# A change to a kernel

A Trainium2 kernel in raw Bass. Each change is traced through the code before it is run; then its result is given, and at the end why.

## The inputs

From the reference program:

~~~python
kernel_name = 'mk_vit_tower_cls_d1_tok_img1024_r4_911b40'
~~~

The reference program's inputs, by name, type and shape:

~~~text
x: float32 [32, 3, 256, 256]
cls_tok: float32 [1, 1, 256]
L0_tok_scharr: float32 [2, 1, 3, 3]
L0_attn_W1: float32 [256, 1024]
L0_attn_b1: float32 [1024]
L0_attn_W2: float32 [256, 256]
L0_attn_b2: float32 [256]
L0_attn_gamma: float32 [256]
L0_attn_beta: float32 [256]
L0_ffn_r1_w: float32 [128, 262]
L0_ffn_r1_b: float32 [128]
L0_ffn_r2_w: float32 [32, 128]
L0_ffn_w_up: float32 [32, 1024, 256]
L0_ffn_w_down: float32 [32, 256, 512]
L0_ffn_a_up: float32 [16, 256, 256]
L0_ffn_a_down: float32 [16, 256, 128]
~~~

## The kernel

This version passes the check below. Parts that the changes do not touch are left out, as marked.

~~~python
from contextlib import ExitStack
import numpy as np
import concourse.bass as bass
from concourse import mybir
P = 128
C3 = 3
D = 256
R = 256
S = R + 1
H = 16
DH = D // H
NE = 32
HID = 128
NST = 8
INTER = 512
AINTER = 128
# ... lines 17 to 28 left out
CI = 0
# ... lines 30 to 95 left out
def build(nc, x, cls_rows, w1, b1uv, b1qk, w2, b2, gb, taps, r1w, r1s, r1m, r1b, r2w, wexp, consts, out,
# ... lines 97 to 104 left out
    with ctx:
        names = set()
        def sb(name, shape, dt=f32):
            return ctx.enter_context(nc.sbuf_tensor(name, shape, dt))
        def sem(name):
            assert name not in names
            names.add(name)
            return ctx.enter_context(nc.semaphore(name))
# ... lines 113 to 118 left out
        ident = cst[:, CI:CI + 128]
# ... lines 120 to 128 left out
        def s0(name, shape, dt=f32):
            return early.enter_context(nc.sbuf_tensor(name, shape, dt))
        at = s0("at", [P, 4, 4, 2, AW])
        qd = [s0(f"qd{i}", [P, 2, 2, 2, D], f32r) for i in range(2)]
        kd = [s0(f"kd{i}", [P, 2, 2, D], f32r) for i in range(2)]
        s0("gap0", [P, 14560 - 14400])
        dup = s0("dup", [P, 2, 2, D])
        qn = s0("qn", [P, 2, D])
        kn = s0("kn", [P, 2, D])
        w1s = s0("w1s", [P, 2, 2, 1024], f32r)
        xb = s0("xb", [P, 2, C3, D])
        g = s0("g", [P, 2, D])
        edge = s0("edge", [P, 2, 2, D])
        xn = s0("xn", [P, 2, D])
        xt = s0("xt", [P, 2, 2, D], f32r)
        uvp = s0("uvp", [P, 2, 512])
        b1uv_sb = s0("b1uv_sb", [P, 512])
        clf = s0("clf", [P, R])
        pre = s0("pre", [P, R])
# ... lines 148 to 154 left out
        tail_r.enter_context(nc.sbuf_tensor("gap1", [P, 22752 + 5 * D], f32))
# ... lines 156 to 168 left out
        def s1(name, shape, dt=f32):
            return ph1.enter_context(nc.sbuf_tensor(name, shape, dt))
# ... lines 171 to 194 left out
        ps_av = [ctx.enter_context(nc.psum_tensor(f"ps_av{i}", [P, 512], f32)) for i in range(2)]
        ps_f = [ctx.enter_context(nc.psum_tensor(f"ps_f{i}", [P, 512], f32)) for i in range(2)]
        def wait(eng, s, value):
            if isinstance(value, int) and value <= 0:
                return
            eng.wait_ge(s, value)
        def mm3(o, lhs, rhs, first, last):
            lh, ll = lhs
            rh, rl = rhs
            nc.tensor.matmul(o, lh, rh, start=first, stop=False)
            nc.tensor.matmul(o, ll, rh, start=False, stop=False)
            return nc.tensor.matmul(o, lh, rl, start=False, stop=last)
        x_loaded, gray_a, gray_sum, gray_out = (sem(n) for n in ("x_loaded", "gray_a", "gray_sum", "gray_out"))
        halo_loaded = [sem(f"halo_loaded{i}") for i in range(2)]
# ... lines 209 to 222 left out
        def gray_red(act, m):
            act.wait_ge(x_loaded, 32 * (m + 1))
            wait(act, gray_out, 16 * m)
            nc.scalar.activation(g[:, :, :], xb[:, :, 0, :], mybir.ActivationFunctionType.Copy,
# ... lines 227 to 252 left out
        base_loaded, loaded, zeroed, filled, zero_set = (sem(n) for n in ("base_loaded", "loaded", "zeroed", "filled", "zero_set"))
        su_dve, su_act, su_pool, su_pe = sem("su_dve"), sem("su_act"), sem("su_pool"), sem("su_pe")
# ... lines 255 to 274 left out
        conv_done, abs_done, h0_done, h0b_done = (sem(n) for n in ("conv_done", "abs_done", "h0_done", "h0b_done"))
        stat_a, ve_a, rs_a, xn_done, xt_ps, xt_hi, xt_done = (sem(n) for n in ("stat_a", "ve_a", "rs_a", "xn_done", "xt_ps", "xt_hi", "xt_done"))
        q_dup, q_hi, q_ready, k_dup, k_hi, k_ready = (sem(n) for n in ("q_dup", "q_hi", "q_ready", "k_dup", "k_hi", "k_ready"))
        qk_ps, qk_act, uv_ps, uv_sum, uv_act = (sem(n) for n in ("qk_ps", "qk_act", "uv_ps", "uv_sum", "uv_act"))
        cls_ps, cls_act, cls_ready, scores, attn, av_ps, av_out = (sem(n) for n in ("cls_ps", "cls_act", "cls_ready", "scores", "attn", "av_ps", "av_out"))
        clt_ps, clt_out = sem("clt_ps"), sem("clt_out")
        cls_kept, avt_ps, y_done = (sem(n) for n in ("cls_kept", "avt_ps", "y_done"))
        stat_z, ve_z, rs_z, z_done, zt_ps, zt_hi, zt_done, w2_ps, h2_done, h2_out = (sem(n) for n in ("stat_z", "ve_z", "rs_z", "z_done", "zt_ps", "zt_hi", "zt_done", "w2_ps", "h2_done", "h2_out"))
        stat_h, ve_h, rs_h, xf_done, xf_out, axf_done = (sem(n) for n in ("stat_h", "ve_h", "rs_h", "xf_done", "xf_out", "axf_done"))
        ratio_a, ratio, sq_root, st_raw, st_hi, st_done, st_ps, xft_ps, xft_hi, xft_done, stt_done, r1_ps, pre_done = (sem(n) for n in ("ratio_a", "ratio", "sq_root", "st_raw", "st_hi", "st_done", "st_ps", "xft_ps", "xft_hi", "xft_done", "stt_done", "r1_ps", "pre_done"))
# ... lines 285 to 297 left out
        bnk, mvk, vek, rsk, sqk = (region(K1 + 232 + 8 * k, [P, w]) for k, w in enumerate((6, 2, 1, 1, 2)))
# ... lines 299 to 330 left out
        hid_load = [sem(f"hid_load{c}") for c in range(4)]
        hid_act, lg_ps, dlog_done, exp_done, den_done, nrm_done = (sem(n) for n in ("hid_act", "lg_ps", "dlog_done", "exp_done", "den_done", "nrm_done"))
# ... lines 333 to 335 left out
        ct_dve, ct_pe, ct_act, ct_pool, ct_xt, ct_st, cls_out, fr_dve, pre_late = (sem(n) for n in (
# ... lines 337 to 339 left out
        pre_out = sem("pre_out")
        bna, bnz, bnh = (sem(n) for n in ("bna", "bnz", "bnh"))
# ... lines 342 to 350 left out
        READ = {"B0": (xt_done, 1, 1), "E": (cls_act, 1, 1), "D0": (y_done, 2, 1), "D1": (y_done, 2, 2),
                "A0": (abs_done, 2, 1), "G0": (pre_done, 1, 1), "B1": (qk_act, 2, 1), "D2": (zt_done, 1, 1),
                "B2": (qk_act, 2, 2), "A1": (abs_done, 2, 2), "D3": (h2_done, 1, 1),
                "B3": (uv_sum, 2, 1), "B4": (uv_sum, 2, 2), "F0": (xft_done, 1, 1)}
# ... lines 355 to 371 left out
        def _(pe):
# ... lines 373 to 381 left out
            def transposes(n, unit, src, ready, value, done):
                pe.wait_ge(ready, value)
                bank_free(pe, n, unit)
                for hf in range(2):
                    for kt in range(2):
                        last = nc.tensor.transpose(bank(unit)[:, kt * 256 + hf * 128:kt * 256 + hf * 128 + 128],
                                                   src[:, hf, kt * 128:kt * 128 + 128], ident)
                last.then_inc(done, 1)
            def proj_qk(n, m, kind, unit):
# ... lines 391 to 393 left out
                for a in range(2):
                    col = 512 + 256 * kind + 128 * a
                    for kt in range(2):
                        last = mm3(bank(unit)[:, 256 * a:256 * a + 256],
                                   (w1s[:, 0, kt, col:col + 128], w1s[:, 1, kt, col:col + 128]),
                                   (xt[:, 0, kt, :], xt[:, 1, kt, :]), kt == 0, kt == 1)
                last.then_inc(qk_ps, 1)
            def proj_uv(n, m, hf, unit):
# ... lines 402 to 404 left out
                for kt in range(2):
                    last = mm3(bank(unit)[:, :],
# ... lines 407 to 417 left out
            def cls_turn(m):
                pe.wait_ge(cls_act, m + 1)
                wait(pe, av_out, 4 * m)
                mine = ps_av[1][:, 320:448].rearrange("p (c k) -> p k c", k=2)
# ... lines 422 to 437 left out
            def weighted(n, r, m, t):
# ... lines 439 to 443 left out
                o = ps_av[t % 2]
# ... lines 445 to 451 left out
            def back(n, r, d, hf):
# ... lines 453 to 459 left out
                for t in range(4):
                    last = nc.tensor.matmul(bank(u)[:, 128 * t:128 * t + 128], avs[:, t, hf * 128:hf * 128 + 128], ident,
                                            is_transpose=True, start=False, stop=t == 3, skip_group_check=True)
                last.then_inc(avt_ps, 1)
            def stats_turn(n, e):
                pe.wait_ge(st_done, e + 1)
                bank_free(pe, n, "G0")
                for hf in range(2):
                    last = nc.tensor.transpose(bank("G0")[0:96, 256 + 128 * hf:384 + 128 * hf], stw[:, hf, :], ident)
                last.then_inc(st_ps, 1)
            def router_pre(n, e):
# ... lines 471 to 473 left out
                for kt in range(2):
                    mm3(o, (r1ws[:, 0, kt, :], r1ws[:, 1, kt, :]), (xft[:, 0, kt, :], xft[:, 1, kt, :]), kt == 0, False)
                nc.tensor.matmul(o, r1st[:, :], stt[:, :], start=False, stop=True).then_inc(r1_ps, 1)
            def proj_out(n, d):
                pe.wait_ge(zt_done, d + 1)
                bank_free(pe, n, "D3")
                for hf in range(2):
                    for kt in range(2):
                        last = mm3(bank("D3")[:, 256 * hf:256 * hf + 256],
# ... lines 483 to 497 left out
            def logits_turn(c, n):
# ... lines 499 to 501 left out
                for b in range(n // 4):
                    last = nc.tensor.transpose(lg(c)[:, 4 * b:4 * b + 4, :].rearrange("p t e -> p (t e)"), hid[c][:, P * b:P * b + P], ident)
# ... lines 504 to 511 left out
            def class_sums():
                pe.wait_ge(cls_kept, NB)
                for t in range(4):
                    last = nc.tensor.transpose(ps_av[0][B, 128 * t:128 * t + 128], clsav[:, t, :], ident)
                last.then_inc(ct_pe, 1)
            def class_rows_turn(rows, ready):
# ... lines 518 to 520 left out
                for kt in range(2):
                    last = nc.tensor.transpose(ps_av[1][:, 128 * kt:128 * kt + 128], rows[:, kt * 128:kt * 128 + 128], ident)
                last.then_inc(ct_pe, 1)
            def class_out():
                pe.wait_ge(ct_dve, ZT_)
                for kt in range(2):
                    last = mm3(ps_av[0][:, 0:256], (ztk[:, 0, kt, :], ztk[:, 1, kt, :]), (w2s[:, 0, kt, :], w2s[:, 1, kt, :]), kt == 0, kt == 1)
                last.then_inc(ct_pe, 1)
            def class_stats_turn():
                pe.wait_ge(ct_dve, ST_)
                nc.tensor.transpose(ps_av[0][0:96, 256:384], stwk[:, :], ident).then_inc(ct_pe, 1)
            def class_pre():
                pe.wait_ge(ct_xt, 1)
                pe.wait_ge(ct_st, 1)
                o = ps_av[1][:, 256:384]
                for kt in range(2):
                    mm3(o, (r1ws[:, 0, kt, :], r1ws[:, 1, kt, :]), (xftk[:, 0, kt, :], xftk[:, 1, kt, :]), kt == 0, False)
                nc.tensor.matmul(o, r1st[:, :], sttk[:, :], start=False, stop=True).then_inc(ct_pe, 1)
            def class_logits():
                pe.wait_ge(ct_act, 5)
                nc.tensor.matmul(ps_av[0][:, 384:384 + NE], pre_cls[:, :], r2w_sb[:, :], start=True, stop=True).then_inc(ct_pe, 1)
            def class_row_turn():
                pe.wait_ge(su_dve, S_CLSN)
                for kt in range(2):
                    last = nc.tensor.transpose(ps_s[1][:, 0, 0, 128 * kt:128 * kt + 128], clsn[:, 128 * kt:128 * kt + 128], ident)
# ... lines 546 to 554 left out
            def shift_rows():
                pe.wait_ge(su_dve, S_GAIN)
                for kt in range(2):
                    last = nc.tensor.matmul(ps_av[1][:, 0:256], betaf[:, kt, :], w2f[:, kt, :], start=kt == 0, stop=kt == 1)
                last.then_inc(su_pe, 1)
            def class_row_uv():
                for kt in range(2):
                    last = nc.tensor.matmul(ps_av[0][:, :], clst[:, kt, :], w1f[:, kt, 0:512], start=kt == 0, stop=kt == 1)
# ... lines 563 to 667 left out
        def _(act):
            def body(n, r):
# ... lines 670 to 696 left out
                def hi_q():
                    act.wait_ge(q_dup, b + 1)
                    wait(act, scores, 4 * (b - 1))
                    nc.scalar.activation(qd[(r + 1) % 2][:, 0, :, :, :].rearrange("p e t q -> p (e t q)"),
                                         dup[:, :, :, :].rearrange("p e t q -> p (e t q)"), ACT.Copy).then_inc(q_hi, 1)
# ... lines 702 to 708 left out
                def class_column():
                    act.wait_ge(clt_ps, c + 1)
                    wait(act, av_ps, 4 * c)
                    nc.scalar.activation(at[:, :, :, :, R].rearrange("p (e a) j k -> p e a (j k)", a=2),
                                         ps_av[1][:, 320:448].rearrange("p (a e x) -> p e a x", a=2, e=8)[:, 0:2, :, :], ACT.Copy).then_inc(clt_out, 1)
                def stats_hi(e=e):
                    act.wait_ge(st_ps, e + 1)
                    wait(act, r1_ps, e)
                    nc.scalar.activation(stt[:, :], bank("G0")[0:96, 256:512], ACT.Copy).then_inc(st_hi, 1)
                def keep_pre(e=e):
# ... lines 719 to 721 left out
                    nc.scalar.activation(pre[:, :], bank("G0")[:, 0:256], ACT.Copy).then_inc(pre_done, 1)
# ... lines 723 to 731 left out
                def av_copy(t):
# ... lines 733 to 736 left out
                    nc.scalar.activation(avs[:, t, 0:R + 1], ps_av[t % 2][:, 0:R + 1], ACT.Copy).then_inc(av_out, 1)
                def turned_hi(dst, unit, ready, read, free, m, done):
                    act.wait_ge(ready, m + 1)
                    wait(act, read, free)
                    nc.scalar.activation(dst[:, 0, :, :].rearrange("p k t -> p (k t)"), bank(unit)[:, :], ACT.Copy).then_inc(done, 1)
# ... lines 742 to 749 left out
                def class_hi(o, i, ready, _):
                    act.wait_ge(ct_pe, ready)
                    nc.scalar.activation(o, i, ACT.Copy).then_inc(ct_act, 1)
# ... lines 753 to 755 left out
                def class_gelu():
                    act.wait_ge(ct_pe, 6)
                    nc.scalar.activation(pre_cls[:, :], ps_av[1][:, 256:384], ACT.Gelu, bias=r1b_c[:, 0:1]).then_inc(ct_act, 1)
                def logit_rows(c, n):
                    act.wait_ge(lg_ps, WIDE_AT[c])
                    nc.scalar.activation(hid[c][:, 0:n * NE], lg(SPARE_BANK[c]).rearrange("p t e -> p (t e)")[:, 0:n * NE], ACT.Copy).then_inc(hid_act, 1)
# ... lines 762 to 802 left out
                if n == NB:
# ... lines 804 to 812 left out
                    class_hi(ztk[:, 0, :, :].rearrange("p k t -> p (k t)"), ps_av[1][:, 0:256], 2, 1)
# ... lines 814 to 817 left out
                    class_hi(xftk[:, 0, :, :].rearrange("p k t -> p (k t)"), ps_av[1][:, 0:256], 4, 0)
# ... lines 819 to 824 left out
                    class_hi(sttk[:, :], ps_av[0][0:96, 256:384], 5, 0)
# ... lines 826 to 879 left out
        def _(dve):
# ... lines 881 to 901 left out
            def body(n, r):
# ... lines 903 to 1007 left out
                def logit_gaps(c):
                    dve.wait_ge(lg_ps, LOGIT_AT[c])
                    nc.vector.tensor_reduce(top[:, c:NT:4], lg(c), AX.X, ALU.max)
                    if c == 0:
                        dve.wait_ge(ct_pe, 7)
                        nc.vector.tensor_reduce(top[:, NT:NQ], ps_av[0][:, 384:384 + NE], AX.X, ALU.max)
                    flink(nc.vector.memset(spare[:, :], 0.0))
                    last = nc.vector.tensor_tensor(dlog[:, c:NT:4, :], lg(c), wide(top[:, c:NT:4], TI), ALU.subtract)
                    if c == 0:
                        last = nc.vector.tensor_tensor(dlog[:, NT, :], ps_av[0][:, 384:384 + NE], top[:, NT:NQ].to_broadcast([P, NE]), ALU.subtract)
# ... lines 1018 to 1068 left out
                def gains():
                    dve.wait_ge(loaded, LOADED)
                    slink(nc.vector.tensor_copy(w1s[:, 0, :, :], w1f))
                    for kt in range(2):
                        nc.vector.scalar_tensor_tensor(r1f[:, kt, :], r1mf, 1.0 / D, r1f[:, kt, :], ALU.mult, ALU.add)
                        nc.vector.tensor_scalar(betaf[:, kt, :], ident, 0.0, gbf[:, 2 + kt:3 + kt], ALU.mult, ALU.add)
# ... lines 1075 to 1093 left out
                def biases():
                    dve.wait_ge(su_pe, 4)
                    slink(nc.vector.tensor_tensor(bias2[:, :], ps_av[1][:, 0:256], b2f, ALU.add), S_BIAS)
                    nc.vector.tensor_tensor(clsr[:, :], clsf, bias2[:, :], ALU.add)
                def class_values():
                    dve.wait_ge(su_pe, 3)
                    slink(nc.vector.tensor_tensor(uvp[:, 0, :], ps_av[0][:, :], b1uv_sb[:, :], ALU.add), S_UVP)
# ... lines 1101 to 1112 left out
                def class_kept():
# ... lines 1114 to 1117 left out
                    nc.vector.memset(ps_av[0][:, :], 0.0)
                    slink(nc.vector.memset(ps_av[1][:, :], 0.0), S_ALL)
# ... lines 1120 to 1159 left out
                if n == NB:
# ... lines 1161 to 1167 left out
                    link(nc.vector.tensor_tensor(yk[B, :].rearrange("p (c e d) -> p e c d", e=2, d=DH),
                                                 ps_av[0][B, :].rearrange("p (e c x) -> p e c x", e=2, c=8)[:, :, :, 0:DH],
# ... lines 1170 to 1183 left out
                    link(nc.vector.tensor_tensor(ztk[:, 1, :, :].rearrange("p k t -> p (k t)"), ps_av[1][:, 0:256],
# ... lines 1185 to 1189 left out
                    link(nc.vector.tensor_tensor(h2k[B, :], ps_av[0][B, 0:256], clsr[B, :], ALU.add))
# ... lines 1191 to 1201 left out
                    nc.vector.tensor_tensor(xftk[:, 1, :, :].rearrange("p k t -> p (k t)"), ps_av[1][:, 0:256],
# ... lines 1203 to 1231 left out
                    nc.vector.scalar_tensor_tensor(sttk[:, :], sttk[:, :].bitcast(f32), cst[0:96, CM3:CM3 + 1], ps_av[0][0:96, 256:384],
# ... lines 1233 to 1491 left out
        WAU = 2 * 2 * INTER
        WDN = WAU + 2 * 2 * AINTER
        WCOL = WDN + 5 * D
        WMID = WDN // 2
        raw_stack = low
        raw = [raw_stack.enter_context(nc.sbuf_tensor(f"raw{i}", [P, WCOL], f32)) for i in range(2)]
        up_load = [sem("up_load0"), sem("up_load1")]
        down_load = [sem("down_load0"), sem("down_load1")]
        router = ExitStack()
        def s2(name, shape, dt=f32):
            return router.enter_context(nc.sbuf_tensor(name, shape, dt))
# ... lines 1503 to 1552 left out
        banks = [ps_av[0], ps_av[1], ps_f[0], ps_f[1]]
# ... lines 1554 to 1556 left out
        rt_dve, gap_done, meta_ready, clsk_ready, consts_set = (sem(n) for n in ("rt_dve", "gap_done", "meta_ready", "clsk_ready", "consts_set"))
        se_ps, secls_ps, se_act, se_ready, cand_set, counted, totals, cut_set = (sem(n) for n in (
            "se_ps", "secls_ps", "se_act", "se_ready", "cand_set", "counted", "totals", "cut_set"))
        sign_done, x_act, x_dve, sum_ps, off_step, off_set, v_ready, kept_ready, vt_ps, vcls_ps = (sem(n) for n in (
            "sign_done", "x_act", "x_dve", "sum_ps", "off_step", "off_set", "v_ready", "kept_ready", "vt_ps", "vcls_ps"))
        hot_hi, hip_done, hot_done, inv_ps, meta_out = (sem(n) for n in ("hot_hi", "hip_done", "hot_done", "inv_ps", "meta_out"))
        @block.sync
        def _(sp):
            for m in range(2):
                sp.dma_start(raw[m][:, 0:WDN], wexp[m, :, 0:WDN]).then_inc(up_load[m], 16)
            sp.dma_start(raw[0][:, WDN:WCOL], wexp[0, :, WDN:WCOL]).then_inc(down_load[0], 16)
# ... lines 1568 to 1575 left out
        def _(act):
            nc.scalar.activation(gap_e[:, :], gap[:, :], ACT.Exp).then_inc(gap_done, 1)
            act.wait_ge(se_ps, 1)
            for b in range(2, 4):
                last = nc.scalar.activation(se[:, 2 * b:2 * b + 2, 1:S], banks[b][:, :].rearrange("p (j s) -> p j s", j=2), ACT.Copy)
# ... lines 1581 to 1598 left out
            for k in range(2):
                act.wait_ge(hot_hi, k + 1)
                for hf in range(2):
                    o, i = (t[:, 0:NT, 0:H3].rearrange("p (j f c) h -> p f j c h", f=2, c=4)[:, hf] for t in (hi_pt[k], at_hi[k]))
                    nc.scalar.activation(o, i, ACT.Copy, scale=cst[:, CP1 + hf:CP1 + hf + 1])
                nc.scalar.activation(hi_pt[k][:, NT, 0:H3], at_hi[k][:, NT, :], ACT.Copy, scale=0.0).then_inc(hip_done, 1)
# ... lines 1605 to 1615 left out
        def _(pe):
            for i in range(TI):
                last = nc.tensor.transpose(banks[i // 4][:, 128 * (i % 4):128 * (i % 4) + 128],
                                           score_t[:, 4 * i:4 * i + 4, :].rearrange("p c e -> p (c e)"), ident)
# ... lines 1620 to 1631 left out
            for col, w in ((3, CBE), (2, CLE)):
                o = ps_s[1][:, 0, 0, col:col + 1]
# ... lines 1634 to 1636 left out
            for half in range(2):
                pe.wait_ge(v_ready, half + 1)
                for i in range(half * TI // 2, (half + 1) * TI // 2):
                    at_ = S * (i // 2) + 1 + 128 * (i % 2)
                    last = nc.tensor.transpose(tiles(half, 32)[:, (4 * i) % 32:(4 * i) % 32 + 4, :].rearrange("p c e -> p (c e)"),
                                               weighed[:, at_:at_ + 128], ident)
                last.then_inc(vt_ps, 1)
            pe.wait_ge(kept_ready, 1)
            nc.tensor.matmul(ps_av[0][0:NB, 0:NE], clsk[:, 0:NB], cst[:, CBE:CBE + NE], start=True, stop=True).then_inc(vcls_ps, 1)
            for k in range(2):
                pe.wait_ge(hip_done, k + 1)
                for i, (q0, q1) in enumerate(pieces):
# ... lines 1649 to 1654 left out
        def _(dve):
# ... lines 1656 to 1687 left out
                    nc.vector.tensor_scalar(junk_v[:, 0:n], score_e[:, 0:n], cand[:, 0:1].bitcast(f32), None, ALU.is_ge, ALU.add,
                                            accum_out=tally2[:, 0:1]).then_inc(counted, 1)
                link(nc.vector.tensor_scalar(base[:, :], cand[:, :], bit | bit >> 1, None, ALU.bitwise_xor))
                dve.wait_ge(totals, b + 1)
                to = (cut, rt_dve) if last_b else (cand, cand_set)
                if last_b:
                    link(nc.vector.tensor_scalar(takei[:, :], ps_s[1][:, 0, 0, 0:1], float(CAP), 1.0, ALU.is_ge, ALU.mult))
                    link(nc.vector.tensor_tensor(to[0][:, :], base[:, :], takei[:, :], ALU.bitwise_or), to[1])
                elif b < 22:
                    link(nc.vector.tensor_scalar(takef[:, :], ps_s[1][:, 0, 0, 0:1], 2.0, ps_s[1][:, 0, 0, 1:2], ALU.mult, ALU.is_ge))
                    link(nc.vector.scalar_tensor_tensor(cand[:, :], takef[:, :], float(bit), base[:, :], ALU.mult, ALU.add), cand_set)
                else:
                    link(nc.vector.tensor_scalar(takei[:, :], ps_s[1][:, 0, 0, 0:1], 2.0, ps_s[1][:, 0, 0, 1:2], ALU.mult, ALU.is_ge))
                    link(nc.vector.scalar_tensor_tensor(cand[:, :], takei[:, :], BITS - 1 - b, base[:, :], ALU.logical_shift_left, ALU.bitwise_or), cand_set)
            link(nc.vector.tensor_scalar(cutf[:, :], cut[:, :].bitcast(f32), TINY, None, ALU.max), cut_set)
            link(nc.vector.tensor_scalar(cand_x[:, 0:SCV], score_e[:, 0:SCV], cutf[:, 0:1], float(LEV - 1), ALU.is_gt, ALU.mult))
            link(nc.vector.scalar_tensor_tensor(cand_x[:, 0:SCV], score_e[:, 0:SCV], cutf[:, 0:1], cand_x[:, 0:SCV], ALU.is_ge, ALU.add,
                                                accum_out=cnt[:, 1:2]), x_dve)
            dve.wait_ge(x_act, 1)
            link(nc.vector.tensor_tensor_scan(rank, cand_x, cand_x, 0.0, ALU.add, ALU.bypass))
            dve.wait_ge(off_set, 1)
            for half in range(2):
                h0_, h1_ = half * CH // 2, (half + 1) * CH // 2
                link(nc.vector.scalar_tensor_tensor(weighed[:, h0_:h1_], rank[:, h0_:h1_], offset[:, 0:1], cand_x[:, h0_:h1_],
                                                    ALU.add, ALU.mult), v_ready)
            link(nc.vector.tensor_tensor(clsk[:, 0:NB].rearrange("p (c j) -> p c j", c=4),
                                         weighed.rearrange("p (j s) -> p j s", s=S)[:, :, 0].unsqueeze(1).to_broadcast([P, 4, JN]),
                                         cst[:, CTM:CTM + NB].rearrange("p (c j) -> p c j", c=4), ALU.mult), kept_ready)
            for g_, n in groups:
                dve.wait_ge(vt_ps, g_ + 1)
                q = slice(32 * g_, 32 * g_ + n)
                link(nc.vector.tensor_tensor(picked[:, q, :], tiles(g_, n), sign_fs[:, q, :], ALU.mult))
                nc.vector.tensor_reduce(mine[:, 0, q], picked[:, q, :], AX.X, ALU.max)
                nc.vector.tensor_reduce(mine[:, 1, q], picked[:, q, :], AX.X, ALU.min)
            dve.wait_ge(vcls_ps, 1)
            link(nc.vector.tensor_tensor(picked[0:NB, NT, :], ps_av[0][0:NB, 0:NE], sign_fs[0:NB, NT, :], ALU.mult))
            nc.vector.tensor_reduce(mine[0:NB, 0, NT:NQ], picked[0:NB, NT, :], AX.X, ALU.max)
            link(nc.vector.tensor_reduce(mine[0:NB, 1, NT:NQ], picked[0:NB, NT, :], AX.X, ALU.min))
            nc.vector.tensor_scalar(ia[:, 0, :], mine[:, 0, :], 1.0 / LEV, None, ALU.mult)
            nc.vector.tensor_scalar(ia[:, 1, :], mine[:, 1, :], -1.0 / LEV, None, ALU.mult)
            nc.vector.tensor_scalar(ib[:, 0, :], mine[:, 0, :], 2.0 ** 24, None, ALU.min)
            link(nc.vector.tensor_scalar(ib[:, 1, :], mine[:, 1, :], -2.0 ** 24, -1.0, ALU.max, ALU.mult))
            nc.vector.tensor_scalar(ia[:, :, :], ia[:, :, :], 15, None, ALU.arith_shift_right)
            link(nc.vector.tensor_scalar(ib[:, :, :], ib[:, :, :], LEV - 1, None, ALU.bitwise_and))
            link(nc.vector.tensor_tensor(slot1[:, :, :], ia[:, :, :], ib[:, :, :], ALU.add))
            link(nc.vector.scalar_tensor_tensor(slot_i[:, :, :], slot1[:, :, :], float(CAP), slot1[:, :, :], ALU.is_le, ALU.mult))
            nc.vector.tensor_scalar(ia[:, :, :], slot_i[:, :, :], 7, None, ALU.arith_shift_right)
            link(nc.vector.tensor_scalar(ib[:, :, :], slot_i[:, :, :], P - 1, None, ALU.bitwise_and))
            for k in range(2):
                nc.vector.scalar_tensor_tensor(hi_two[:, k, :, :], who[:, k, :].unsqueeze(2).to_broadcast([P, NQ, 2]), 3.0,
                                               ia[:, k, :].unsqueeze(2).to_broadcast([P, NQ, 2]), ALU.mult, ALU.add)
                last = nc.vector.tensor_copy(lo_two[:, k, :, :], ib[:, k, :].unsqueeze(2).to_broadcast([P, NQ, 2]))
            link(last)
            for k in range(2):
                link(nc.vector.tensor_tensor(by2(at_hi[k]), row2(iota_h, H3), twos(hi_two[:, k, :, :], H3), ALU.is_equal), hot_hi)
            for k in range(2):
                for q0, q1 in pieces:
                    nc.vector.tensor_tensor(by2(hi_pt[k][:, q0:q1, H3:2 * H3]), by2(at_hi[k][:, q0:q1, :]), twos(code2[:, :, :], H3)[:, q0:q1], ALU.mult)
                    nc.vector.tensor_tensor(by2(at_lo[k][:, q0:q1, :]), row2(iota_l, P)[:, q0:q1], twos(lo_two[:, k, :, :], P)[:, q0:q1],
                                            ALU.is_equal).then_inc(hot_done, 1)
            dve.wait_ge(inv_ps, 1)
            nc.vector.tensor_scalar(vacant[:, :], ps_f[0][:, H3:2 * H3], 0.0, None, ALU.is_equal)
            link(nc.vector.tensor_scalar(source[:, :], ps_f[0][:, H3:2 * H3], float(S), -float(S), ALU.mult, ALU.add))
            nc.vector.tensor_tensor(vacant[:, :], vacant[:, :], cst[:, CEM:CEM + H3], ALU.mult)
            link(nc.vector.tensor_tensor(source[:, :], source[:, :], ps_f[0][:, 0:H3], ALU.add))
            link(nc.vector.tensor_tensor(slot_token[:, :], source[:, :], vacant[:, :], ALU.add))
            link(nc.vector.memset(slot_token[0:1, 0:H3:3], NTOK))
        block_stack.close()
        router.close()
        low.close()
        CW = CAP + CAP % 2
        slot_tiles = [(s0, min(P, CW - s0)) for s0 in range(0, CW, P)]
        ST = len(slot_tiles)
        experts = ExitStack()
        def s3(name, shape, dt=f32):
            return experts.enter_context(nc.sbuf_tensor(name, shape, dt))
        whi = [s3(f"whi{i}", [P, WCOL], f32r) for i in range(2)]
        wlo = [s3(f"wlo{i}", [P, WCOL], f32r) for i in range(2)]
        xet = [s3(f"xet{i}", [P, 2, 2, CW], f32r) for i in range(2)]
        hs = [s3(f"hs{i}", [P, 2, 5, CW], f32r) for i in range(2)]
# ... lines 1768 to 1773 stand in the diff
        is0 = [s3(f"is0{i}", [P, ST]) for i in range(2)]
# ... lines 1775 to 1781 stand in the diff
        up_piece = [(WPC * i, WPC * i + WPC) for i in range(UPP)]
        dn_piece = [(WDN + 640 * i, WDN + 640 * i + 640) for i in range(DNP)]
        def there(m):
            return not isinstance(m, int) or 0 <= m < NE
        def expert_steps(eng, body):
            for n in range(-1, 4):
                body(n, n % 2)
            with eng.Fori(0, (NE - 8) // 2) as i:
                for k in range(2):
                    body(i * 2 + (4 + k), k)
            for n in range(NE - 4, NE + 1):
                body(n, n % 2)
        block_stack = ExitStack()
        block = block_stack.enter_context(nc.Block())
        def load_count(m, r, per):
            return (m // 2 + 1) * per if isinstance(m, int) else (m + (2 - r)) * (per // 2)
        @block.sync
        def _(sp):
            def load_up(m, r):
                if there(m):
                    if isinstance(m, int) and m == 2:
                        sp.wait_ge(xe_load[0], 16 * ST)
                    wait(sp, w_lo_up, UPP * (m - 1))
                    sp.dma_start(raw[r][:, 0:WDN], wexp[bass.ds(m, 1), :, 0:WDN].rearrange("o p w -> (o p) w")).then_inc(up_load[r], 16)
            def load_down(m, r):
                if there(m):
                    wait(sp, w_lo_dn, DNP * (m - 1))
                    sp.dma_start(raw[r][:, WDN:WCOL], wexp[bass.ds(m, 1), :, WDN:WCOL].rearrange("o p w -> (o p) w")).then_inc(down_load[r], 16)
            def body(n, r):
                if not isinstance(n, int) or n >= 0:
                    load_down(n + 1, 1 - r)
                load_up(n + 3, 1 - r)
            expert_steps(sp, body)
        @block.tensor
        def _(pe):
            def up(n, r, j):
                if j == 0:
                    pe.wait_ge(w_lo_up, UPP * (n + 1))
                    pe.wait_ge(xet_done, n + 1)
                b = (5 * r + j) % 2
                wait(pe, h_done, 5 * n + j - 1)
                for part in range(2):
                    for kt in range(2):
                        if j < 4:
                            col = kt * 1024 + part * INTER + j * 128
                        else:
                            col = WAU + kt * 2 * AINTER + part * AINTER
                        last = mm3(ps_s[b][:, part, :, :].rearrange("p k q -> p (k q)")[:, 0:CW],
                                   (whi[r][:, col:col + 128], wlo[r][:, col:col + 128]),
# ... lines 1831 to 1862 stand in the diff
                pe.wait_ge(xe_load[r], load_count(m, r, 16 * ST))
                wait(pe, xet_done, m)
                for kt in range(2):
                    for st, (s0, w) in enumerate(slot_tiles):
                        last = nc.tensor.transpose(ps_f[kt][:, s0:s0 + w], xe[r][0:w, st, kt * 128:kt * 128 + 128], ident[0:w, 0:w])
                    last.then_inc(xet_ps, 1)
            def body(n, r):
                if there(n):
                    up(n, r, 0)
# ... lines 1872 to 1877 stand in the diff
                    up(n, r, 2)
                down(n - 1, 1 - r, 1)
# ... lines 1880 to 1886 stand in the diff
        @block.scalar
        def _(act):
            def gate(n, r, j):
                act.wait_ge(up_ps, 5 * n + j + 1)
                wait(act, h_done, 5 * n + j - 1)
                b = (5 * r + j) % 2
                nc.scalar.activation(sg[b][:, :], ps_s[b][:, 0, :, :].rearrange("p k q -> p (k q)")[:, 0:CW], ACT.Silu).then_inc(gate_act, 1)
            def split_up(m, r, k, first=False):
                if not there(m) or isinstance(m, int) and m < 2 and not first:
                    return
                if k == 0:
                    act.wait_ge(up_load[r], load_count(m, r, 16))
                    wait(act, up_ps, 5 * (m - 1))
                lo, hi = up_piece[k]
                nc.scalar.activation(whi[r][:, lo:hi], raw[r][:, lo:hi], ACT.Copy).then_inc(w_hi_up, 1)
            def split_down(m, r, k):
                if not there(m):
# ... lines 1904 to 1910 stand in the diff
                if not there(m):
                    return
                if st == 0:
# ... lines 1914 to 1922 stand in the diff
                wait(act, up_ps, 5 * (m - 1))
                for kt in range(2):
                    act.wait_ge(xet_ps, 2 * m + kt + 1)
                    nc.scalar.activation(xet[r][:, 0, kt, :], ps_f[kt][:, 0:CW], ACT.Copy).then_inc(xet_hi, 1)
            def body(n, r):
                if isinstance(n, int) and n == -1:
                    for m in range(2):
                        for k in range(UPP):
                            split_up(m, m, k, True)
                    nc.scalar.activation(sg[0][0:1, 0:1], cst[0:1, 0:1], ACT.Silu)
                    turned_hi(0, 0)
                    return
                if there(n):
                    gate(n, r, 0)
                split_up(n + 1, 1 - r, 0)
# ... lines 1938 to 1955 stand in the diff
        @block.vector
        def _(dve):
            def hidden(n, r, j):
                if not there(n):
# ... lines 1960 to 1966 stand in the diff
                    nc.vector.tensor_tensor(hm[b][:, :], o, sg[b][:, :], ALU.mult).then_inc(h_done, 1)
                else:
                    nc.vector.scalar_tensor_tensor(hm[b][:, :], o, 0.05, sg[b][:, :], ALU.mult, ALU.mult).then_inc(h_done, 1)
            def hidden_lo(n, r, j):
                if not there(n):
                    return
                b = (5 * r + j) % 2
                dve.wait_ge(h_done, 5 * n + j + 1)
                nc.vector.tensor_copy(hs[r][:, 0, j, :], hm[b][:, :]).then_inc(h_hi, 1)
                dve.wait_ge(h_hi, 5 * n + j + 1)
                nc.vector.tensor_tensor(hs[r][:, 1, j, :], hm[b][:, :], hs[r][:, 0, j, :].bitcast(f32), ALU.subtract).then_inc(h_lo, 1)
            def split_lo(piece, done, ready, count, r):
                lo, hi = piece
                dve.wait_ge(ready, count)
                nc.vector.tensor_tensor(wlo[r][:, lo:hi], raw[r][:, lo:hi], whi[r][:, lo:hi].bitcast(f32), ALU.subtract).then_inc(done, 1)
            def row_weight(m, r):
                dve.wait_ge(xe_load[r], load_count(m, r, 16 * ST))
                wait(dve, ye_done, ST * (m - 1))
                mine = cst[:, CIO + m:CIO + m + 1] if isinstance(m, int) else cst[:, bass.ds(m + CIO, 1)]
                nc.vector.scalar_tensor_tensor(is0[r][:, :], xe[r][:, :, D + 2], mine, xe[r][:, :, D], ALU.is_equal, ALU.mult)
                nc.vector.scalar_tensor_tensor(wd[r][:, :], xe[r][:, :, D + 2], mine, xe[r][:, :, D + 1], ALU.not_equal, ALU.mult).then_inc(w_part, 1)
                dve.wait_ge(w_part, m + 1)
                nc.vector.tensor_tensor(weight[r][:, :], is0[r][:, :], wd[r][:, :], ALU.add).then_inc(w_ready, 1)
            def turned_lo(m, r):
                if not there(m):
                    return
                for kt in range(2):
                    dve.wait_ge(xet_hi, 2 * m + kt + 1)
                    last = nc.vector.tensor_tensor(xet[r][:, 1, kt, :], ps_f[kt][:, 0:CW], xet[r][:, 0, kt, :].bitcast(f32), ALU.subtract)
                last.then_inc(xet_done, 1)
            def up_lo(m, r, k, first=False):
                if there(m) and (first or not isinstance(m, int) or m >= 2):
                    split_lo(up_piece[k], w_lo_up, w_hi_up, UPP * m + k + 1, r)
            def down_lo(m, r, k):
                if there(m):
                    split_lo(dn_piece[k], w_lo_dn, w_hi_dn, DNP * m + k + 1, r)
            def body(n, r):
                if isinstance(n, int) and n == -1:
                    for m in range(2):
                        for k in range(UPP):
                            up_lo(m, m, k, True)
                    turned_lo(0, 0)
                    row_weight(0, 0)
                    return
                hidden(n, r, 0)
                hidden_lo(n, r, 0)
                hidden(n, r, 1)
                up_lo(n + 1, 1 - r, 0)
                hidden_lo(n, r, 1)
                up_lo(n + 1, 1 - r, 1)
                hidden(n, r, 2)
                down_lo(n, r, 0)
                hidden_lo(n, r, 2)
                turned_lo(n + 1, 1 - r)
                hidden(n, r, 3)
                up_lo(n + 1, 1 - r, 2)
                hidden_lo(n, r, 3)
                if there(n + 1):
                    row_weight(n + 1, 1 - r)
                up_lo(n + 1, 1 - r, 3)
                down_lo(n, r, 1)
                hidden(n, r, 4)
                hidden_lo(n, r, 4)
            expert_steps(dve, body)
        @block.gpsimd
        def _(pool):
            last_row = pool.to_reg(NTOK + SLOTS - 1)
            def gather(m):
                if not there(m):
                    return
                r = m % 2
                wait(pool, xet_ps, 2 * (m - 1))
                wait(pool, w_ready, m - 1)
                for st, (s0, w) in enumerate(slot_tiles):
                    nc.gpsimd.indirect_dma_start(
                        out=xe[r][0:w, st, :], out_offset=None, in_=token_rows,
                        in_offset=bass.IndirectOffsetOnAxis(ap=slot_token[0:w, 3 * m + st:3 * m + st + 1], axis=0),
                        bounds_check=last_row, oob_is_err=True).then_inc(xe_load[r], 16)
            for i in range(2):
                last = nc.gpsimd.memset(xe[i][64:P, ST - 1, :], 0.0)
# ... lines 2047 to 2050 left out
            for m in range(NE):
                gather(m + 2)
                wait(pool, added, 16 * ST * m)
                for st, (s0, w) in enumerate(slot_tiles):
                    pool.wait_ge(ye_done, ST * m + st + 1)
                    nc.gpsimd.indirect_dma_start(
                        out=out, out_offset=bass.IndirectOffsetOnAxis(ap=slot_token[0:w, 3 * m + st:3 * m + st + 1], axis=0),
                        in_=ye[m % 2][0:w, st, :], in_offset=None, bounds_check=last_row, oob_is_err=True,
                        compute_op=ALU.add).then_inc(added, 16)
            pool.wait_ge(added, 16 * ST * NE)
# ... lines 2061 to 2098 left out
~~~

## The check

Each version is built for the chip and then run in the instruction-level simulator with its race detector on. The run must end, and the outputs must be finite and agree with the reference within bounds. A version can fail by a data race, a semaphore race, a deadlock, NaN or inf, wrong values, a read of memory that it has not written, or a refusal by the build. The simulator fills memory that was never written with NaN and refuses most reads of bytes that still belong to an earlier tile. The race detector takes semaphore waits and drains, with what follows from them, as order. Queue order serves between TensorE's matmuls and transposes, except in the row-tile case below; on another engine it does not order a compute instruction's write after an earlier compute instruction's read, whatever the distance. It also counts as data races, when nothing orders them, two engines on one PSUM bank and 32-partition quadrant, reads included; two matmuls from different row tiles of one tiling mode into one bank and quadrant; and two Pool instructions in which different Q7 cores both read or both write the same 16 partitions, the cores being counted from each operand's start partition. A wait on an engine's compute instruction covers its earlier compute instructions. Most reads of SBUF or PSUM bytes last written under another tensor's name are refused, padding included.

## Change 1, to the kernel above

~~~diff
--- before.py
+++ after.py
@@ -1768,6 +1768,7 @@
         xe = [s3(f"xe{i}", [P, ST, ROW]) for i in range(2)]
         s3("over_raw", [P, POOL_COLS + 2 * WCOL - 4 * WCOL - 28 * CW - 2 * ST * ROW])
         ye = [s3(f"ye{i}", [P, ST, D]) for i in range(2)]
+        yt = s3("yt", [P, 2, CW])
         sg = [s3(f"sg{i}", [P, CW]) for i in range(2)]
         hm = [s3(f"hm{i}", [P, CW]) for i in range(2)]
         weight = [s3(f"weight{i}", [P, ST]) for i in range(2)]
@@ -1775,7 +1776,8 @@
         wd = [s3(f"wd{i}", [P, ST]) for i in range(2)]
         xe_load = [sem("xe_load0"), sem("xe_load1")]
         w_hi_up, w_hi_dn, w_lo_up, w_lo_dn, xet_ps, xet_hi, xet_done = (sem(n) for n in ("w_hi_up", "w_hi_dn", "w_lo_up", "w_lo_dn", "xet_ps", "xet_hi", "xet_done"))
-        up_ps, gate_act, h_done, h_hi, h_lo, down_ps, ye_done = (sem(n) for n in ("up_ps", "gate_act", "h_done", "h_hi", "h_lo", "down_ps", "ye_done"))
+        up_ps, gate_act, h_done, h_hi, h_lo, down_ps, yt_done, back_ps, ye_done = (sem(n) for n in (
+            "up_ps", "gate_act", "h_done", "h_hi", "h_lo", "down_ps", "yt_done", "back_ps", "ye_done"))
         w_part, w_ready, added, tail_clear = (sem(n) for n in ("w_part", "w_ready", "added", "tail_clear"))
         UPP, DNP = 4, 2
         WPC = WDN // UPP
@@ -1831,32 +1833,38 @@
                                    (xet[r][:, 0, kt, :], xet[r][:, 1, kt, :]), kt == 0, kt == 1)
                 last.then_inc(up_ps, 1)
             assert ST == 3
-            def down_part(r, st, j0, j1):
-                s0, w = slot_tiles[st]
+            def down_part(r, hf, j0, j1):
                 for j in range(j0, j1):
-                    col = WDN + j * D
-                    last = mm3(ps_av[(ST * r + st) % 2][0:w, 0:D], (hs[r][:, 0, j, s0:s0 + w], hs[r][:, 1, j, s0:s0 + w]),
-                               (whi[r][:, col:col + D], wlo[r][:, col:col + D]), j == 0, j == 4)
+                    col = WDN + j * D + 128 * hf
+                    last = mm3(ps_av[hf][:, 0:CW], (whi[r][:, col:col + 128], wlo[r][:, col:col + 128]),
+                               (hs[r][:, 0, j, :], hs[r][:, 1, j, :]), j == 0, j == 4)
                 return last
-            def down(m, r, st):
+            def down(m, r, hf):
                 if not there(m):
                     return
-                if st == 0:
+                if hf == 0:
                     pe.wait_ge(h_lo, 5 * m + 5)
                     pe.wait_ge(w_lo_dn, DNP * (m + 1))
-                wait(pe, ye_done, ST * m + st - 1)
-                down_part(r, st, 0, 5).then_inc(down_ps, 1)
+                wait(pe, ye_done, ST * (m - 1) + 2 + hf)
+                down_part(r, hf, 0, 5).then_inc(down_ps, 1)
             def down_last(m, r):
                 pe.wait_ge(h_lo, 5 * m + 4)
                 pe.wait_ge(w_lo_dn, DNP * (m + 1))
-                wait(pe, ye_done, ST * m)
+                pe.wait_ge(ye_done, ST * m)
                 down_part(r, 0, 0, 4)
                 down_part(r, 1, 0, 4)
                 pe.wait_ge(h_lo, 5 * m + 5)
                 down_part(r, 0, 4, 5).then_inc(down_ps, 1)
                 down_part(r, 1, 4, 5).then_inc(down_ps, 1)
-                pe.wait_ge(ye_done, ST * m + 1)
-                down_part(r, 2, 0, 5).then_inc(down_ps, 1)
+            def back_rows(m):
+                if not there(m):
+                    return
+                pe.wait_ge(yt_done, 2 * m + 2)
+                for st, (s0, w) in enumerate(slot_tiles):
+                    for hf in range(2):
+                        last = nc.tensor.transpose(ps_av[st // 2][0:w, 256 * (st % 2) + 128 * hf:256 * (st % 2) + 128 * hf + 128],
+                                                   yt[:, hf, s0:s0 + w], ident)
+                    last.then_inc(back_ps, 1)
             def turn(m, r):
                 if not there(m):
                     return
@@ -1872,6 +1880,7 @@
                     up(n, r, 1)
                 if isinstance(n, int) and n == NE:
                     down_last(n - 1, 1 - r)
+                    back_rows(n - 1)
                     return
                 down(n - 1, 1 - r, 0)
                 if there(n):
@@ -1880,7 +1889,7 @@
                 turn(n + 1, 1 - r)
                 if there(n):
                     up(n, r, 3)
-                down(n - 1, 1 - r, 2)
+                back_rows(n - 1)
                 if there(n):
                     up(n, r, 4)
             expert_steps(pe, body)
@@ -1904,7 +1913,7 @@
                     return
                 if k == 0:
                     act.wait_ge(down_load[r], load_count(m, r, 16))
-                    wait(act, down_ps, ST * (m - 1))
+                    wait(act, down_ps, 2 * (m - 1))
                 lo, hi = dn_piece[k]
                 nc.scalar.activation(whi[r][:, lo:hi], raw[r][:, lo:hi], ACT.Copy).then_inc(w_hi_dn, 1)
             def weigh(m, r, st):
@@ -1914,9 +1923,16 @@
                     act.wait_ge(w_ready, m + 1)
                     wait(act, added, 16 * ST * (m - 1))
                 w = slot_tiles[st][1]
-                act.wait_ge(down_ps, ST * m + st + 1)
-                nc.scalar.activation(ye[r][0:w, st, :], ps_av[(ST * r + st) % 2][0:w, 0:D], ACT.Copy,
+                act.wait_ge(back_ps, ST * m + max(st + 1, 2))
+                nc.scalar.activation(ye[r][0:w, st, :], ps_av[st // 2][0:w, 256 * (st % 2):256 * (st % 2) + D], ACT.Copy,
                                      scale=weight[r][0:w, st:st + 1]).then_inc(ye_done, 1)
+            def keep_half(m, hf):
+                if not there(m):
+                    return
+                if hf == 0:
+                    wait(act, back_ps, ST * m)
+                act.wait_ge(down_ps, 2 * m + hf + 1)
+                nc.scalar.activation(yt[:, hf, :], ps_av[hf][:, 0:CW], ACT.Copy).then_inc(yt_done, 1)
             def turned_hi(m, r):
                 if not there(m):
                     return
@@ -1938,18 +1954,19 @@
                 if there(n):
                     gate(n, r, 1)
                 split_up(n + 1, 1 - r, 1)
-                weigh(n - 1, 1 - r, 0)
                 split_down(n, r, 0)
+                keep_half(n - 1, 0)
                 if there(n):
                     gate(n, r, 2)
                 split_up(n + 1, 1 - r, 2)
-                weigh(n - 1, 1 - r, 1)
+                keep_half(n - 1, 1)
                 turned_hi(n + 1, 1 - r)
                 if there(n):
                     gate(n, r, 3)
                 split_up(n + 1, 1 - r, 3)
-                weigh(n - 1, 1 - r, 2)
                 split_down(n, r, 1)
+                for st in range(ST):
+                    weigh(n - 1, 1 - r, st)
                 if there(n):
                     gate(n, r, 4)
             expert_steps(act, body)
@@ -1960,7 +1977,7 @@
                     return
                 b = (5 * r + j) % 2
                 dve.wait_ge(gate_act, 5 * n + j + 1)
-                wait(dve, down_ps, ST * (n - 1))
+                wait(dve, down_ps, 2 * (n - 1))
                 o = ps_s[b][:, 1, :, :].rearrange("p k q -> p (k q)")[:, 0:CW]
                 wait(dve, h_lo, 5 * n + j - 1)
                 if j < 4:
~~~

### Trace

1. The diff, in its order.
 - Adds `yt` [P, 2, CW] f32 after `ye`.
 - Adds semaphores `yt_done` and `back_ps`.
 - `down_part` is turned round: the weights are stationary, `hs` moves, and the output is `ps_av[hf][:, 0:CW]`. `down` runs 2 halves per expert instead of 3 tiles, with a new `ye_done` wait. `down_last` loses its third tile.
 - `back_rows` transposes `yt` into `ps_av[st // 2]`.
 - The PE body calls `back_rows(n - 1)` where `down(..., 2)` stood, and again at n = NE.
 - `split_down` waits on `down_ps` at 2(m-1). `weigh` waits on `back_ps` and reads new columns. `keep_half` is new.
 - The ACT body is reordered, with all weighs after `split_down(n, r, 1)`.
 - `hidden` waits on `down_ps` at 2(n-1).

2. `yt` and space. The growth is 8·CW bytes per partition. With ST = 3, CW is at most 384, so at most 3072 bytes. `POOL_COLS` and the persistent tensors are left out, so the total cannot be formed. `over_raw` sums only the tensors before it. `yt` comes after it, so the padding over the raw region is unchanged.

3. Operand shapes. Does the turned product compute the same thing? The stationary operand `whi[r][:, col:col + 128]` has col = WDN + jD + 128hf, with partitions as the hidden index. The moving operand `hs[r][:, 0, j, :]` is [128, CW]. The output is [128 features of half hf, CW slots]. CW ≤ 384 fp32 is at most 1536 bytes, within one 2 KiB bank. `mm3` still gives high·high, low·high and high·low, now with the weight and hidden roles exchanged; all three terms remain. Both operands are f32r written by ACT or DVE, and the last column is WDN + 4·256 + 128 + 128 = WCOL. The product is right.

4. `back_rows` shapes. The input `yt[:, hf, s0:s0+w]` has 128 partitions and w columns, the identity is 128×128, and the output is [w, 128]. Columns: st 0 goes to bank 0 at 0 to 255, st 1 to bank 0 at 256 to 511, st 2 to bank 1 at 0 to 255. `weigh` reads `256 * (st % 2)` for D = 256 columns of `ps_av[st // 2]`, the same places and the same w rows. Could a later transpose's start flag spoil an earlier one in the bank? The Trainium skill's PSUM page says that the flag clears bits and not data, and nothing accumulates here. Closed.

5. Who writes `yt` before it is read? `keep_half(m, 0)` and `(m, 1)` write all CW columns of both halves. `pe.wait_ge(yt_done, 2 * m + 2)` covers both: 2 for m = 0, 64 for m = 31. Overwrite: `keep_half(m, 0)` waits for `back_ps` 3m, so all transposes of m-1 are finished. The hf = 1 copy follows that wait on the same engine.

6. PSUM banks, with the Trainium skill's rule that two engines on one bank and quadrant collide, reads included.
 - `keep_half(m, 0)` reads bank 0 after `down_ps` 2m+1. PE may then write only bank 1 (`down(m, 1)`) or the unrelated banks of `up` and `turn`.
 - `keep_half(m, 1)` waits for 2m+2. Transposes into either bank wait for both copies.
 - `weigh` st 0 needs `back_ps` 3m + max(1, 2) = 3m+2. Does it meet the st 1 transposes in bank 0? The max is exactly what orders it after them; st 2 goes to bank 1. Tile 2 waits for 3m+3.
 - `down(m, 0)` waits for `ye_done` 3(m-1)+2: for m = 1, 2, both bank 0 reads. `down(1, 1)` waits for 3, the bank 1 read. For m = 0 the values are -1 and 0, which `wait` skips.
 - `down_last` waits for 93 = 3·31, all reads of expert 30.
 No pair is left open.

7. Renumbered `down_ps`, 2 per expert. `hidden(n)` overwrites `hs[r]`, last read by `down(n-2)`, whose count ends at 2(n-1). `split_down(m)` overwrites the down columns of `whi[r]`, read by m-2, also 2(m-1). The `wlo` write follows `w_hi_dn`, hence the same wait. At n = 2 both wait for 2. In the Fori loop these are expressions of the same form as `2 * m + kt + 1`. In `down_last` the two increments give 63 and 64, as `keep_half(31, …)` expects.

8. Deadlock in a middle trip n.
 - PE: up0, up1, down(n-1,0), up2, down(n-1,1), turn(n+1), up3, back(n-1), up4.
 - ACT: gate0, gate1, split_down(n,0), keep(n-1,0), gate2, keep(n-1,1), turned_hi(n+1), gate3, split_down(n,1), three weighs, gate4.
 - `down(n-1, 0)` needs `h_lo` 5n and `w_lo_dn` 2n, both from trip n-1, and weighs of n-2 from trip n-1.
 - Keeps need downs, which PE issues before the ups that later gates need. `back` needs keep(n-1,1), which stands before gate3. The weighs need `back`, which follows up3; ACT has met up3 at gate3. up4 follows `back` and gate4 follows the weighs.

9. DVE could close a cycle: `row_weight(n+1)` waits for `ye_done` 3n, all weighs of n-1, and now stands in DVE before `down_lo(n, 1)`. Do those weighs need a later DVE result? They need `w_ready` n (DVE trip n-2), `added` 48(n-2), and `back_ps` 3n. The last needs up3, which asks only for `h_done` 5n+2, and turn(n+1), which asks for `xet_done` n+1 from the earlier trip. `split_down(n, 1)` waits for nothing beyond what its k = 0 part already waited for. So DVE is released.

10. Pool: `gather(n+1)` follows the scatter of n-2, which needs `ye_done` 3(n-1), reached in trip n-1. `weigh(n-1)` needs the scatter of n-3. `ye_done` still rises in tile order 0, 1, 2, as the scatter waits expect.

11. Ends. n = -1 and n = 0: `there` drops back for m = -2 and -1, and keep and weigh for m = -1; at n = -1 ACT's body returns before them. n = 32: PE runs `down_last(31)` and `back_rows(31)`; ACT runs two keeps and three weighs; `ye_done` ends at 96. Every new semaphore is raised by one engine only, and nothing clears one.

12. Arithmetic. The contraction is still split the same way, `yt` is fp32, and the weight is applied per slot row after the turn back. The extra pass is an fp32 transpose, the kind `turn` uses for `xe`.

13. Weighing: no step left a fault. The riskiest new access is the weigh of tile 0 in bank 0 beside the tile 1 transposes, closed by `max(st + 1, 2)`; next is the `yt` overwrite, closed by `wait(act, back_ps, ST * m)`. The remaining doubt is the unseen space total. The forecast is a pass.

Verdict before the run: it passes the check (chance of passing: 86 in 100).

### Result

The version passed the check. It also gave the right result on a Trainium2 chip.

## Why change 1 passed

A near version failed with a data race:

~~~text
PsumBankConflict: PSUM bank conflict (core 0): Activation READ(ps_av0) and the earlier PE WRITE(ps_av0) both use PSUM bank 4, partitions 0-31, and nothing orders them: the earlier instruction is PE instruction #6765 and engine Activation is only synchronized with PE instructions through #6763.
Prior Instruction I-16605 :  PE Matmult out=[dt.float32@ps_av0_set+384:[[512, 128], [1, 128]]] in=[dt.float32@cst_set:[[1534, 128], [1, 128]], dt.float32@yt_set+450:[[644, 128], [1, 128]]] start_tensor_calc=True stop_tensor_calc=True is_transpose=True tile_size=(128, 128) tile_position=(0, 0)  update:S[back_ps]++1
[cut]
~~~

From that version to this one:

~~~diff
--- before.py
+++ after.py
@@ -1924,5 +1924,5 @@
                     wait(act, added, 16 * ST * (m - 1))
                 w = slot_tiles[st][1]
-                act.wait_ge(back_ps, ST * m + st + 1)
+                act.wait_ge(back_ps, ST * m + max(st + 1, 2))
                 nc.scalar.activation(ye[r][0:w, st, :], ps_av[st // 2][0:w, 256 * (st % 2):256 * (st % 2) + D], ACT.Copy,
                                      scale=weight[r][0:w, st:st + 1]).then_inc(ye_done, 1)
~~~

`back_rows` puts tiles 0 and 1 side by side in `ps_av[0]` (columns 0 to 255 and 256 to 511) and tile 2 in `ps_av[1]`, raising `back_ps` once per tile. `weigh` for tile 0 reads columns 0 to 255. Those bytes are ready at 3m+1, but PE then still writes tile 1's transposes into the same bank. `act.wait_ge(back_ps, ST * m + max(st + 1, 2))` holds the read until 3m+2, and the next transposes go to the other bank.

The near version waited for `ST * m + st + 1`, which is 3m+1 for tile 0. Its message fits: ACT is synchronized through #6763, likely tile 0's last transpose. The conflicting write #6765 goes to `ps_av0` +384, which is 256 + 128, from `yt` +450. The row of 644 gives CW = 322, and 450 = 322 + 128, so it is half 1 of tile 1, two transposes later.

The deciding rule is the check's and the Trainium skill's PSUM page's: two engines on one bank and 32-partition quadrant must be ordered, reads included and disjoint columns included. The page reports such collisions as a hardware error with mostly wrong reads. No chip run of the near version is shown. The passing version ran correctly there.

The trace in hindsight. The forecast was right. Step 6 decided it: it names the tile 0 read beside the tile 1 transposes in bank 0 and closes it with the `max`, the very line the near version lacks.

Step 7 has one false statement: "`hidden(n)` overwrites `hs[r]`". `hidden` writes `hm[b]`; `hidden_lo` writes `hs[r]`, later on the same engine and behind waits on `hidden`'s result, so the `down_ps` wait of 2(n-1) still covers it.

The word "now" in step 9 misleads: the diff does not move `row_weight` in DVE, which already stood before `down_lo(n, 1)`. What moved is the weighs in ACT, which now follow `split_down(n, r, 1)`. The step's conclusion stands.

Step 2 left the space total open because of left-out lines. The build settles it, and CW = 322 makes `yt` 2576 bytes per partition, within the stated bound of 3072. Steps 8 to 10 found no deadlock, and the run ended.

To carry over. When a change packs several transposes into one PSUM bank with a semaphore count for each, check that the first reader on another engine waits for the last write into that bank and quadrant, not just for its own columns, unless the later writes wait for that read.
